# Time-decay context attention, then top-2 expert adapters with residuals

A Trainium2 kernel in raw Bass, and a series of changes to it. Each change is traced through the code, then its result is given.

The kernel handles 4096 token rows in eight groups of 512, with one instruction stream per engine and hand-placed semaphores between them. For each group it normalises `x`, weighs the context by an exponential, runs decay scans, divides, adds the result to `x`, normalises again, routes to two of eight experts and adds the expert and shared adapters. Setup code stages the weights through a ring of buffers, splits them into high and low parts, and carries group 0 as far as its routing. The loop body for group `g` then runs the adapters of `g`, the attention and routing of `g + 1`, and the loads and first statistics of `g + 2`. The three slots of `xs` rotate by group, and the PSUM tensors `down_ps`, `up_ps` and `work_ps` are reused inside every body.

## The inputs

The reference program's inputs, by name, type and shape:

~~~text
x: float32 [16, 256, 512]
ctx_2048: float32 [16, 256, 512]
g_xattn: float32 [1]
g_ffn: float32 [1]
L0_xattn_time_decay: float32 [512]
L0_xattn_time_first: float32 [512]
L0_ffn_gate_w: float32 [8, 512]
L0_ffn_wd: float32 [8, 128, 512]
L0_ffn_bd: float32 [8, 128]
L0_ffn_wu: float32 [8, 512, 128]
L0_ffn_bu: float32 [8, 512]
L0_ffn_ws_d: float32 [128, 512]
L0_ffn_bs_d: float32 [128]
L0_ffn_ws_u: float32 [512, 128]
L0_ffn_bs_u: float32 [512]
~~~

## The kernel

This version passes the check below.

~~~python
import numpy as np
import concourse.bass as bass
from concourse import mybir
from contextlib import ExitStack
B, T, C = 16, 256, 512
NE, BOT = 8, 128
P = 128
NH = NE + 1
GT = 512
SEQS = GT // T
NG = B * T // GT
NT = GT // P
NC = C // P
XS = 3
GATE = NC * NE
KB = 3 * NE + 3
SLOT = T + 1
EPS = 1e-5
O_ID = 0
O_BD = O_ID + P
O_TD = O_BD + NH
O_TF = O_TD + NC
O_GX = O_TF + NC
O_GF = O_GX + 1
O_IOTA = O_GF + 1
O_LOROW = O_IOTA + NE
O_HISIGN = O_LOROW + 1
O_SEL = O_HISIGN + 1
O_GW = O_SEL + NE
N_SMALL = O_GW + GATE
NW = NH * NC * BOT // C
RING = 4
def build(nc, x, ctx, smalls, bias_rows, w_down, w_up, out):
    F32, F32R, U32 = mybir.dt.float32, mybir.dt.float32r, mybir.dt.uint32
    ACT = mybir.ActivationFunctionType
    ALU = mybir.AluOpType
    x_d = x.rearrange("(g t p) c -> g t p c", t=NT, p=P)
    ctx_d = ctx.rearrange("(g t p) c -> g t p c", t=NT, p=P)
    out_d = out.rearrange("(g t p) c -> g t p c", t=NT, p=P)
    stack = ExitStack()
    with stack:
        def sb(name, shape, dt=F32):
            return stack.enter_context(nc.sbuf_tensor(name, shape, dt))
        def ps(name, shape):
            return stack.enter_context(nc.psum_tensor(name, shape, F32))
        def sem(name):
            return stack.enter_context(nc.semaphore(name))
        wd_hi = sb("wd_hi", [P, GATE + NH * NC * BOT], F32R)
        wd_lo = sb("wd_lo", [P, GATE + NH * NC * BOT], F32R)
        wu_hi = sb("wu_hi", [P, NH, C], F32R)
        wu_lo = sb("wu_lo", [P, NH, C], F32R)
        h_hi = sb("h_hi", [P, NH, GT], F32R)
        h_lo = sb("h_lo", [P, NH, GT], F32R)
        n_hi = sb("n_hi", [P, NC, GT], F32R)
        n_lo = sb("n_lo", [P, NC, GT], F32R)
        xs = sb("xs", [P, XS, NT, C])
        pk = sb("pk", [P, NT, C])
        cv = sb("cv", [P, NT, C])
        nd = sb("nd", [P, NC, 2, SEQS, SLOT])
        gl = sb("gl", [P, 2, GT])
        combT = sb("combT", [KB, GT], F32R)
        bias_r = sb("bias_r", [KB, C], F32R)
        sm = sb("sm", [P, N_SMALL])
        sel = sb("sel", [KB, NE], F32R)
        decay = sb("decay", [P, NC])
        s_old = sb("s_old", [P, NC])
        s_new = sb("s_new", [P, NC])
        tmp4 = sb("tmp4", [P, NC])
        tg = sb("tg", [P, 4])
        bn = sb("bn", [P, NT, 6])
        mv1 = sb("mv1", [P, NT, 2])
        ve1 = sb("ve1", [P, NT])
        rs1 = sb("rs1", [P, NT])
        nm1 = sb("nm1", [P, NT])
        bn2 = sb("bn2", [P, NT, 6])
        mv2 = sb("mv2", [P, NT, 2])
        ve2 = sb("ve2", [P, NT])
        rs2 = sb("rs2", [P, NT])
        nm2 = sb("nm2", [P, NT])
        mhalf = sb("mhalf", [P, NT])
        lg = sb("lg", [P, NT, NE])
        top = sb("top", [P, NT, 8])
        topi = sb("topi", [P, NT, 8], U32)
        gap = sb("gap", [P, NT])
        th = sb("th", [P, NT])
        wt = sb("wt", [P, 2, NT])
        oh = sb("oh", [P, 2, NT, NE])
        comb = sb("comb", [P, NT, KB], F32R)
        down_ps = ps("down_ps", [P, 2, GT])
        up_ps = ps("up_ps", [P, 2, C])
        work_ps = ps("work_ps", [P, 4, C])
        ident = sm[:, O_ID:O_ID + P]
        ident_k = sm[0:NE, O_ID:O_ID + NE]
        recip = cv
        bias_raw = xs[0:KB, 2, NT - 1, :]
        logit_sb = gl[0:NE, 1, :]
        def stage(n):
            return gl[:, 0, :] if n % RING == RING - 1 else xs[:, 2, n % RING, :]
        def down_at(i):
            return work_ps[:, 2, :] if i == NH - 1 else down_ps[:, i % 2, :]
        def normed(t):
            return nd[:, t, 1, :, 0:T]
        def normed_cols(t, c):
            s, at = c * P // T, c * P % T
            return nd[:, t, 1, s, at:at + P]
        def y_cols(c, t):
            s, at = t * P // T, t * P % T
            return nd[:, c, 0, s, at:at + P]
        def halves(ap):
            return ap.rearrange("p (s t) -> p s t", s=SEQS)
        small_in = sem("small_in")
        bias_in = sem("bias_in")
        w_in = [sem(f"w_in{n}") for n in range(RING)]
        x_in = [sem(f"x_in{t}") for t in range(NT)]
        ctx_in = [sem(f"ctx_in{t}") for t in range(NT)]
        slot_free = [sem(f"slot_free{t}") for t in range(NT)]
        w_hi = sem("w_hi")
        wd_split = sem("wd_split")
        wu_split = sem("wu_split")
        u_split = sem("u_split")
        tanh_done = sem("tanh_done")
        decay_step = sem("decay_step")
        scales_done = sem("scales_done")
        tg_done = sem("tg_done")
        const_step = sem("const_step")
        bn1_step = sem("bn1_step")
        ve1_done = sem("ve1_done")
        rs1_done = sem("rs1_done")
        nm1_done = sem("nm1_done")
        p_done = sem("p_done")
        pv_done = sem("pv_done")
        t_done = sem("t_done")
        sc_done = sem("sc_done")
        scan_done = sem("scan_done")
        nd_done = sem("nd_done")
        ln_done = sem("ln_done")
        r0_done = sem("r0_done")
        dr_done = sem("dr_done")
        r1_done = sem("r1_done")
        y_done = sem("y_done")
        yT_done = sem("yT_done")
        x1_done = sem("x1_done")
        bn2_step = sem("bn2_step")
        ve2_done = sem("ve2_done")
        rs2_done = sem("rs2_done")
        nm2_done = sem("nm2_done")
        hn_done = sem("hn_done")
        hT_done = sem("hT_done")
        n_hi_done = sem("n_hi_done")
        n_lo_done = sem("n_lo_done")
        logit_done = sem("logit_done")
        logit_out = sem("logit_out")
        lgT_done = sem("lgT_done")
        gate_step = sem("gate_step")
        th_done = sem("th_done")
        combT_ps = sem("combT_ps")
        combT_sb = sem("combT_sb")
        cb_done = sem("cb_done")
        down_done = sem("down_done")
        gelu_done = sem("gelu_done")
        mult_done = sem("mult_done")
        h_hi_done = sem("h_hi_done")
        h_lo_done = sem("h_lo_done")
        up_done = sem("up_done")
        fin_done = sem("fin_done")
        GS = 20
        CONSTS = 10
        block = stack.enter_context(nc.Block())
        def early(eng, value):
            if not isinstance(value, int):
                eng.compute_val(value)
            return value
        def over_groups(eng, body):
            with eng.Fori(0, NG // XS) as turn:
                for j in range(XS):
                    body(turn * XS + j, j, True, True)
            body(NG - 2, (NG - 2) % XS, True, False)
            body(NG - 1, (NG - 1) % XS, False, False)
        @block.sync
        def _(sp):
            def load_x(g, slot, t):
                sp.dma_start(xs[:, slot, t, :], x_d[g, t, :, :]).then_inc(x_in[t], 16)
            def load_ctx(g, t):
                sp.dma_start(cv[:, t, :], ctx_d[g, t, :, :]).then_inc(ctx_in[t], 16)
            def load_weights(n):
                if n >= RING:
                    m = n - RING
                    if m < NW:
                        sp.wait_ge(wd_split, m + 1)
                    else:
                        sp.wait_ge(wu_split, m - NW + 1)
                src = w_down[:, n * C:(n + 1) * C] if n < NW else w_up[:, (n - NW) * C:(n - NW + 1) * C]
                sp.dma_start(stage(n), src).then_inc(w_in[n % RING], 16)
            for t in range(NT):
                load_x(0, 0, t)
            sp.dma_start(sm[:, :], smalls).then_inc(small_in, 16)
            for t in range(NT):
                load_ctx(0, t)
            sp.dma_start(bias_raw, bias_rows).then_inc(bias_in, 16)
            for n in range(NW):
                load_weights(n)
            for t in range(NT):
                load_x(1, 1, t)
            for n in range(NW, 2 * NW):
                load_weights(n)
            for t in range(NT):
                sp.wait_ge(y_done, t + 1)
                load_ctx(1, t)
            sp.wait_ge(wu_split, NW)
            sp.wait_ge(const_step, CONSTS)
            for t in range(NT):
                sp.sem_inc(slot_free[t], 16)
            def body(g, slot, more, ahead):
                if ahead:
                    free, loaded = early(sp, g * 16 + 16), early(sp, g * 16 + 32)
                    for t in range(NT):
                        sp.wait_ge(slot_free[t], free)
                        sp.wait_ge(x_in[t], loaded)
                        load_x(g + 2, (slot + 2) % XS, t)
                    for t in range(NT):
                        sp.wait_ge(y_done, g * NC + NC + t + 1)
                        load_ctx(g + 2, t)
                for t in range(NT):
                    sp.wait_ge(fin_done, g * NT + t + 1)
                    sp.dma_start(out_d[g, t, :, :], xs[:, slot, t, :]).then_inc(slot_free[t], 16)
            over_groups(sp, body)
            for t in range(NT):
                sp.wait_ge(slot_free[t], NG * 16 + 16)
        @block.tensor
        def _(pe):
            def transpose_chunk(G, c, first=False):
                pe.wait_ge(p_done, G * NT + NT)
                pe.wait_ge(pv_done, G * NT + NT)
                if c < 2 and not first:
                    pe.wait_ge(n_hi_done, G * NC)
                    pe.wait_ge(n_lo_done, G * NC)
                    pe.wait_ge(gate_step, G * GS - GS + 5)
                if c >= 2:
                    pe.wait_ge(nd_done, G * NC + c - 1)
                pair = 2 * (c % 2)
                for s, src in enumerate((cv, pk)):
                    for t in range(NT):
                        last = nc.tensor.transpose(work_ps[:, pair + s, t * P:(t + 1) * P],
                                                   src[:, t, c * P:(c + 1) * P], ident)
                last.then_inc(t_done, 1)
            def transpose_y(G):
                pe.wait_ge(y_done, G * NC + NC)
                pe.wait_ge(gelu_done, G * NH)
                for t in range(NT):
                    for c in range(NC):
                        last = nc.tensor.transpose(work_ps[:, t, c * P:(c + 1) * P], y_cols(c, t), ident)
                    last.then_inc(yT_done, 1)
            def transpose_normed(G):
                pe.wait_ge(hn_done, G * NT + NT)
                for c in range(NC):
                    for t in range(NT):
                        last = nc.tensor.transpose(work_ps[:, c, t * P:(t + 1) * P], normed_cols(t, c), ident)
                    last.then_inc(hT_done, 1)
            def gate(G):
                pe.wait_ge(n_hi_done, G * NC + NC)
                pe.wait_ge(n_lo_done, G * NC + NC)
                k = 0
                for w, n in ((wd_hi, n_hi), (wd_hi, n_lo), (wd_lo, n_hi)):
                    for c in range(NC):
                        last = nc.tensor.matmul(work_ps[:, 3, :], w[:, c * NE:c * NE + P], n[:, c, :],
                                                start=(k == 0), stop=(k == 3 * NC - 1))
                        k += 1
                last.then_inc(logit_done, 1)
                copied = early(pe, G + 1)
                pe.wait_ge(small_in, 16)
                pe.wait_ge(logit_out, copied)
                for t in range(NT):
                    last = nc.tensor.transpose(work_ps[:, 3, t * NE:(t + 1) * NE],
                                               logit_sb[:, t * P:(t + 1) * P], ident_k)
                last.then_inc(lgT_done, 1)
            def down(g, i, more):
                if i == 0:
                    pe.wait_ge(n_hi_done, g * NC + NC)
                    pe.wait_ge(n_lo_done, g * NC + NC)
                if i == NH - 1:
                    if more:
                        pe.wait_ge(nd_done, g * NC + 2 * NC)
                elif i >= 2:
                    pe.wait_ge(gelu_done, g * NH + i - 1)
                k = 0
                for w, n in ((wd_hi, n_hi), (wd_hi, n_lo), (wd_lo, n_hi)):
                    for c in range(NC):
                        at = GATE + (i * NC + c) * BOT
                        last = nc.tensor.matmul(down_at(i), w[:, at:at + BOT], n[:, c, :],
                                                start=(k == 0), stop=(k == 3 * NC - 1))
                        k += 1
                last.then_inc(down_done, 1)
            def comb_transpose(g):
                pe.wait_ge(gate_step, g * GS + GS)
                for t in range(NT):
                    last = nc.tensor.transpose(up_ps[0:KB, 1, t * P:(t + 1) * P],
                                               comb[:, t, :].bitcast(F32), ident)
                last.then_inc(combT_ps, 1)
            def comb_spread(g, i):
                if i <= 2:
                    pe.wait_ge(combT_sb, g + 1)
                else:
                    pe.wait_ge(mult_done, g * NH + i - 1)
                nc.tensor.matmul(up_ps[:, (i + 1) % 2, :], sel[:, i - 1:i].to_broadcast([KB, P]), combT[:, :],
                                 start=True, stop=True).then_inc(cb_done, 1)
            def up(g, t):
                if t < 2:
                    pe.wait_ge(mult_done, g * NH + NH - 1 + t)
                else:
                    pe.wait_ge(fin_done, g * NT + t - 1)
                cols = slice(t * P, (t + 1) * P)
                nc.tensor.matmul(up_ps[:, t % 2, :], combT[:, cols], bias_r[:, :], start=True, stop=False)
                for i in range(NH):
                    if t == 0:
                        pe.wait_ge(h_hi_done, g * NH + i + 1)
                        pe.wait_ge(h_lo_done, g * NH + i + 1)
                    for k, (h, w) in enumerate(((h_hi, wu_hi), (h_hi, wu_lo), (h_lo, wu_hi))):
                        last = nc.tensor.matmul(up_ps[:, t % 2, :], h[:, i, cols], w[:, i, :],
                                                start=False, stop=(i == NH - 1 and k == 2))
                last.then_inc(up_done, 1)
            pe.wait_ge(small_in, 16)
            for c in range(NC):
                transpose_chunk(0, c, first=True)
            transpose_y(0)
            transpose_normed(0)
            pe.wait_ge(wd_split, NW)
            pe.wait_ge(const_step, CONSTS)
            gate(0)
            def body(g, slot, more, ahead):
                for i in range(NH):
                    down(g, i, more)
                    if more and i in (0, 1, 2, 4):
                        transpose_chunk(g + 1, (0, 1, 2, None, 3)[i])
                    if i == 0:
                        comb_transpose(g)
                    else:
                        comb_spread(g, i)
                up(g, 0)
                if more:
                    transpose_y(g + 1)
                up(g, 1)
                up(g, 2)
                if more:
                    transpose_normed(g + 1)
                up(g, 3)
                if more:
                    gate(g + 1)
            pe.wait_ge(wu_split, NW)
            over_groups(pe, body)
        @block.scalar
        def _(act):
            def exp_k(G, slot, t):
                act.wait_ge(nm1_done, G + 1)
                act.wait_ge(t_done, G * NC)
                nc.scalar.activation(pk[:, t, :], xs[:, slot, t, :], ACT.Exp, bias=nm1[:, t:t + 1],
                                     scale=rs1[:, t:t + 1]).then_inc(p_done, 1)
            def scan_copy(G, c):
                act.wait_ge(t_done, G * NC + c + 1)
                act.wait_ge(hT_done, G * NC)
                pair = 2 * (c % 2)
                nc.scalar.activation(nd[:, c, :, :, 1:SLOT],
                                     work_ps[:, pair:pair + 2, :].rearrange("p k (s t) -> p k s t", s=SEQS),
                                     ACT.Copy, scale=s_old[:, c:c + 1]).then_inc(sc_done, 1)
            def first_reciprocals(G):
                for c in range(NC):
                    act.wait_ge(nd_done, G * NC + c + 1)
                    act.wait_ge(t_done, G * NC + NC)
                    nc.scalar.activation(halves(recip[:, c, :]), nd[:, c, 1, :, 0:T], ACT.Ln).then_inc(ln_done, 1)
                for c in range(NC):
                    act.wait_ge(ln_done, G * NC + c + 1)
                    nc.scalar.activation(recip[:, c, :], recip[:, c, :], ACT.Exp, scale=-1.0).then_inc(r0_done, 1)
            def norm(G, slot, t):
                act.wait_ge(nm2_done, 2 * G + t // 2 + 1)
                act.wait_ge(y_done, G * NC + NC)
                nc.scalar.activation(normed(t), halves(xs[:, slot, t, :]), ACT.Identity, bias=nm2[:, t:t + 1],
                                     scale=rs2[:, t:t + 1]).then_inc(hn_done, 1)
            def norm_hi(G, c):
                act.wait_ge(hT_done, G * NC + c + 1)
                act.wait_ge(down_done, G * NH)
                nc.scalar.activation(n_hi[:, c, :], work_ps[:, c, :], ACT.Copy).then_inc(n_hi_done, 1)
            def gate_act(G):
                act.wait_ge(logit_done, G + 1)
                act.wait_ge(h_lo_done, G * NH)
                nc.scalar.activation(logit_sb, work_ps[0:NE, 3, :], ACT.Copy).then_inc(logit_out, 1)
                act.wait_ge(gate_step, G * GS + 6)
                nc.scalar.activation(th[:, :], gap[:, :], ACT.Tanh, scale=0.5).then_inc(th_done, 1)
            def comb_copy(g):
                act.wait_ge(combT_ps, g + 1)
                nc.scalar.activation(combT[:, :], up_ps[0:KB, 1, :], ACT.Copy).then_inc(combT_sb, 1)
            def gelu(g, i):
                act.wait_ge(down_done, g * NH + i + 1)
                if i == 1:
                    act.wait_ge(lgT_done, g + 1)
                if i >= 2:
                    act.wait_ge(h_lo_done, g * NH + i - 1)
                nc.scalar.activation(gl[:, i % 2, :], down_at(i), ACT.Gelu,
                                     bias=sm[:, O_BD + i:O_BD + i + 1]).then_inc(gelu_done, 1)
            def block_hi(g, i):
                act.wait_ge(mult_done, g * NH + i + 1)
                nc.scalar.activation(h_hi[:, i, :], gl[:, i % 2, :], ACT.Copy).then_inc(h_hi_done, 1)
            def weight_hi(n):
                act.wait_ge(w_in[n % RING], 16 * (n // RING + 1))
                dst = wd_hi[:, GATE + n * C:GATE + (n + 1) * C] if n < NW else wu_hi[:, n - NW, :]
                nc.scalar.activation(dst, stage(n), ACT.Copy).then_inc(w_hi, 1)
            def second_half(G, slot):
                for t in range(NT):
                    norm(G, slot, t)
                for c in range(NC):
                    norm_hi(G, c)
                gate_act(G)
            act.wait_ge(small_in, 16)
            nc.scalar.activation(th[:, 0:2], sm[:, O_GX:O_GX + 2], ACT.Tanh).then_inc(tanh_done, 1)
            nc.scalar.activation(tmp4[:, :], sm[:, O_TD:O_TD + NC], ACT.Exp).then_inc(decay_step, 1)
            act.wait_ge(decay_step, 1)
            nc.scalar.activation(decay[:, :], tmp4[:, :], ACT.Exp, scale=-1.0).then_inc(decay_step, 1)
            act.wait_ge(u_split, 2)
            nc.scalar.activation(s_old[:, :], s_old[:, :], ACT.Exp, scale=-1.0).then_inc(scales_done, 1)
            nc.scalar.activation(s_new[:, :], s_new[:, :], ACT.Exp).then_inc(scales_done, 1)
            for t in range(NT):
                exp_k(0, 0, t)
            act.wait_ge(scales_done, 2)
            for c in range(NC):
                scan_copy(0, c)
                weight_hi(c)
            first_reciprocals(0)
            for n in range(NC, NW):
                weight_hi(n)
            for t in range(NT):
                exp_k(1, 1, t)
            second_half(0, 0)
            for n in range(NW, 2 * NW):
                weight_hi(n)
            act.wait_ge(wu_split, NW)
            def body(g, slot, more, ahead):
                for i in range(6):
                    gelu(g, i)
                    if i == 0:
                        comb_copy(g)
                    else:
                        block_hi(g, i - 1)
                    if more and i in (1, 2, 3, 5):
                        scan_copy(g + 1, (None, 0, 1, 2, None, 3)[i])
                block_hi(g, 5)
                if more:
                    first_reciprocals(g + 1)
                gelu(g, 6)
                gelu(g, 7)
                block_hi(g, 6)
                block_hi(g, 7)
                gelu(g, 8)
                block_hi(g, 8)
                if ahead:
                    for t in range(NT):
                        exp_k(g + 2, (slot + 2) % XS, t)
                if more:
                    second_half(g + 1, (slot + 1) % XS)
            over_groups(act, body)
        @block.vector
        def _(dve):
            V = nc.vector
            def stats1(G, slot):
                for t in range(NT):
                    dve.wait_ge(x_in[t], G * 16 + 16)
                    V.bn_stats(bn[:, t, :], xs[:, slot, t, :]).then_inc(bn1_step, 1)
                measured = early(dve, G * 2 * NT + NT)
                dve.wait_ge(x_in[0], 16)
                dve.wait_ge(bn1_step, measured)
                for t in range(NT):
                    V.bn_aggr(mv1[:, t, :], bn[:, t, :]).then_inc(bn1_step, 1)
                dve.wait_ge(bn1_step, G * 2 * NT + 2 * NT)
                V.tensor_scalar(ve1[:, :], mv1[:, :, 1], EPS, None, ALU.add).then_inc(ve1_done, 1)
            def shift1(G):
                dve.wait_ge(rs1_done, G + 1)
                dve.wait_ge(p_done, G * NT)
                V.scalar_tensor_tensor(nm1[:, :], mv1[:, :, 0], -1.0, rs1[:, :], ALU.mult,
                                       ALU.mult).then_inc(nm1_done, 1)
            def scan(G, c):
                dve.wait_ge(sc_done, G * NC + c + 1)
                V.tensor_copy(nd[:, c, :, :, 0:1], nd[:, c, :, :, 1:2]).then_inc(scan_done, 1)
                dve.wait_ge(scan_done, G * 5 * NC + 5 * c + 1)
                for k in range(2):
                    for s in range(SEQS):
                        V.tensor_tensor_scan(nd[:, c, k, s, 1:SLOT], decay[:, c:c + 1].to_broadcast([P, T]),
                                             nd[:, c, k, s, 1:SLOT], 0.0, ALU.mult, ALU.add).then_inc(scan_done, 1)
                dve.wait_ge(scan_done, G * 5 * NC + 5 * (c + 1))
                pair = 2 * (c % 2)
                V.scalar_tensor_tensor(nd[:, c, :, :, 0:T],
                                       work_ps[:, pair:pair + 2, :].rearrange("p k (s t) -> p k s t", s=SEQS),
                                       s_new[:, c:c + 1], nd[:, c, :, :, 0:T], ALU.mult,
                                       ALU.add).then_inc(nd_done, 1)
            def quotient(G, c):
                dve.wait_ge(dr_done, G * NC + c + 1)
                V.scalar_tensor_tensor(halves(recip[:, c, :]), nd[:, c, 1, :, 0:T], 2.0, halves(recip[:, c, :]),
                                       ALU.subtract, ALU.mult).then_inc(r1_done, 1)
                dve.wait_ge(r1_done, G * NC + c + 1)
                V.tensor_tensor(nd[:, c, 0, :, 0:T], nd[:, c, 0, :, 0:T], halves(recip[:, c, :]),
                                ALU.mult).then_inc(y_done, 1)
            def residual(G, slot, t):
                dve.wait_ge(yT_done, G * NT + t + 1)
                V.scalar_tensor_tensor(xs[:, slot, t, :], work_ps[:, t, :], tg[:, 0:1], xs[:, slot, t, :],
                                       ALU.mult, ALU.add).then_inc(x1_done, 1)
                dve.wait_ge(x1_done, G * NT + t + 1)
                V.bn_stats(bn2[:, t, :], xs[:, slot, t, :]).then_inc(bn2_step, 1)
            def stats2(G, pair):
                measured = early(dve, G * 2 * NT + 4 * pair + 2)
                dve.wait_ge(x_in[0], 16)
                dve.wait_ge(bn2_step, measured)
                for t in (2 * pair, 2 * pair + 1):
                    V.bn_aggr(mv2[:, t, :], bn2[:, t, :]).then_inc(bn2_step, 1)
                dve.wait_ge(bn2_step, G * 2 * NT + 4 * pair + 4)
                at = slice(2 * pair, 2 * pair + 2)
                V.tensor_scalar(ve2[:, at], mv2[:, at, 1], EPS, None, ALU.add).then_inc(ve2_done, 1)
            def shift2(G, pair):
                dve.wait_ge(rs2_done, 2 * G + pair + 1)
                dve.wait_ge(hn_done, G * NT)
                at = slice(2 * pair, 2 * pair + 2)
                V.scalar_tensor_tensor(nm2[:, at], mv2[:, at, 0], -1.0, rs2[:, at], ALU.mult,
                                       ALU.mult).then_inc(nm2_done, 1)
            def norm_lo(G, c):
                dve.wait_ge(n_hi_done, G * NC + c + 1)
                V.tensor_tensor(n_lo[:, c, :], work_ps[:, c, :], n_hi[:, c, :].bitcast(F32),
                                ALU.subtract).then_inc(n_lo_done, 1)
            def routing(G):
                base = G * GS
                dve.wait_ge(lgT_done, G + 1)
                V.tensor_copy(lg[:, :, :], work_ps[:, 3, 0:NT * NE].rearrange("p (t e) -> p t e", t=NT)) \
                    .then_inc(gate_step, 1)
                for t in range(NT):
                    V.max(top[:, t, :], work_ps[:, 3, t * NE:(t + 1) * NE]).then_inc(gate_step, 1)
                dve.wait_ge(gate_step, base + 5)
                V.tensor_tensor(gap[:, :], top[:, :, 0], top[:, :, 1], ALU.subtract).then_inc(gate_step, 1)
                for t in range(NT):
                    V.max_index(topi[:, t, :], top[:, t, :], lg[:, t, :]).then_inc(gate_step, 1)
                dve.wait_ge(gate_step, base + 10)
                for k in range(2):
                    V.tensor_tensor(oh[:, k, :, :],
                                    sm[:, O_IOTA:O_IOTA + NE].unsqueeze(1).to_broadcast([P, NT, NE]),
                                    topi[:, :, k:k + 1].to_broadcast([P, NT, NE]), ALU.is_equal) \
                        .then_inc(gate_step, 1)
                dve.wait_ge(th_done, G + 1)
                V.tensor_scalar(wt[:, 0, :], th[:, :], tg[:, 2:3], tg[:, 2:3], ALU.mult, ALU.add) \
                    .then_inc(gate_step, 1)
                V.tensor_scalar(wt[:, 1, :], th[:, :], tg[:, 3:4], tg[:, 2:3], ALU.mult, ALU.add) \
                    .then_inc(gate_step, 1)
                dve.wait_ge(gate_step, base + 14)
                for k in range(2):
                    V.tensor_tensor(oh[:, k, :, :], oh[:, k, :, :],
                                    wt[:, k, :].unsqueeze(2).to_broadcast([P, NT, NE]), ALU.mult) \
                        .then_inc(gate_step, 1)
                dve.wait_ge(gate_step, base + 16)
                V.tensor_tensor(lg[:, :, :], oh[:, 0, :, :], oh[:, 1, :, :], ALU.add).then_inc(gate_step, 1)
                dve.wait_ge(gate_step, base + 17)
                dve.wait_ge(combT_ps, G)
                V.tensor_copy(comb[:, :, 0:NE], lg[:, :, :]).then_inc(gate_step, 1)
                V.tensor_copy(comb[:, :, 2 * NE:3 * NE], lg[:, :, :]).then_inc(gate_step, 1)
                dve.wait_ge(gate_step, base + 18)
                V.tensor_tensor(comb[:, :, NE:2 * NE], lg[:, :, :], comb[:, :, 0:NE].bitcast(F32),
                                ALU.subtract).then_inc(gate_step, 1)
            def mult(g, i):
                dve.wait_ge(gelu_done, g * NH + i + 1)
                if i == 0:
                    V.tensor_scalar(gl[:, 0, :], gl[:, 0, :], tg[:, 1:2], None, ALU.mult).then_inc(mult_done, 1)
                else:
                    dve.wait_ge(cb_done, g * NE + i)
                    V.tensor_tensor(gl[:, i % 2, :], up_ps[:, (i + 1) % 2, :], gl[:, i % 2, :],
                                    ALU.mult).then_inc(mult_done, 1)
            def finish(g, slot, t):
                dve.wait_ge(up_done, g * NT + t + 1)
                V.tensor_tensor(xs[:, slot, t, :], up_ps[:, t % 2, :], xs[:, slot, t, :],
                                ALU.add).then_inc(fin_done, 1)
            V.memset(mhalf[:, :], -0.5).then_inc(const_step, 1)
            stats1(0, 0)
            dve.wait_ge(small_in, 16)
            V.tensor_scalar(s_old[:, :], sm[:, O_TF:O_TF + NC], 0.0, None, ALU.max).then_inc(u_split, 1)
            V.tensor_scalar(s_new[:, :], sm[:, O_TF:O_TF + NC], 0.0, None, ALU.min).then_inc(u_split, 1)
            shift1(0)
            dve.wait_ge(tanh_done, 1)
            for k, (col, f) in enumerate(((0, -1.0), (1, 1.0), (1, 0.5), (1, -0.5))):
                V.tensor_scalar(tg[:, k:k + 1], th[:, col:col + 1], f, None, ALU.mult).then_inc(tg_done, 1)
            dve.wait_ge(tg_done, 4)
            for col in (3 * NE, 3 * NE + 2):
                V.tensor_copy(comb[:, :, col], tg[:, 1:2].to_broadcast([P, NT])).then_inc(const_step, 1)
            dve.wait_ge(const_step, 3)
            V.tensor_tensor(comb[:, :, 3 * NE + 1], tg[:, 1:2].to_broadcast([P, NT]),
                            comb[:, :, 3 * NE].bitcast(F32), ALU.subtract).then_inc(const_step, 1)
            V.tensor_copy(sel[:, :], sm[0:KB, O_SEL:O_SEL + NE]).then_inc(const_step, 1)
            V.tensor_copy(wd_hi[:, 0:GATE], sm[:, O_GW:O_GW + GATE]).then_inc(const_step, 1)
            dve.wait_ge(const_step, 6)
            V.tensor_tensor(wd_lo[:, 0:GATE], sm[:, O_GW:O_GW + GATE], wd_hi[:, 0:GATE].bitcast(F32),
                            ALU.subtract).then_inc(const_step, 1)
            dve.wait_ge(decay_step, 2)
            dve.wait_ge(scales_done, 2)
            for c in range(NC):
                scan(0, c)
            dve.wait_ge(bias_in, 16)
            V.tensor_copy(bias_r[:, :], bias_raw).then_inc(const_step, 1)
            dve.wait_ge(const_step, 8)
            V.tensor_scalar(bias_raw, bias_raw, sm[0:KB, O_LOROW:O_LOROW + 1], None, ALU.mult) \
                .then_inc(const_step, 1)
            dve.wait_ge(const_step, 9)
            V.scalar_tensor_tensor(bias_r[:, :], bias_r[:, :].bitcast(F32), sm[0:KB, O_HISIGN:O_HISIGN + 1],
                                   bias_raw, ALU.mult, ALU.add).then_inc(const_step, 1)
            for c in range(NC):
                quotient(0, c)
            stats1(1, 1)
            shift1(1)
            for pair in range(2):
                residual(0, 0, 2 * pair)
                residual(0, 0, 2 * pair + 1)
                stats2(0, pair)
            shift2(0, 0)
            shift2(0, 1)
            for c in range(NC):
                norm_lo(0, c)
            routing(0)
            for n in range(NW):
                dve.wait_ge(w_hi, NW + n + 1)
                V.tensor_tensor(wu_lo[:, n, :], stage(NW + n), wu_hi[:, n, :].bitcast(F32),
                                ALU.subtract).then_inc(wu_split, 1)
            def body(g, slot, more, ahead):
                G, slot1 = g + 1, (slot + 1) % XS
                mult(g, 0)
                if more:
                    scan(G, 0)
                mult(g, 1)
                if more:
                    scan(G, 1)
                mult(g, 2)
                if more:
                    scan(G, 2)
                mult(g, 3)
                if ahead:
                    stats1(g + 2, (slot + 2) % XS)
                mult(g, 4)
                if more:
                    scan(G, 3)
                mult(g, 5)
                if ahead:
                    shift1(g + 2)
                if more:
                    quotient(G, 0)
                    quotient(G, 1)
                mult(g, 6)
                if more:
                    quotient(G, 2)
                mult(g, 7)
                if more:
                    quotient(G, 3)
                mult(g, 8)
                finish(g, slot, 0)
                if more:
                    residual(G, slot1, 0)
                    residual(G, slot1, 1)
                    stats2(G, 0)
                    residual(G, slot1, 2)
                    shift2(G, 0)
                    residual(G, slot1, 3)
                    stats2(G, 1)
                finish(g, slot, 1)
                if more:
                    shift2(G, 1)
                finish(g, slot, 2)
                if more:
                    for c in range(NC):
                        norm_lo(G, c)
                finish(g, slot, 3)
                if more:
                    routing(G)
            over_groups(dve, body)
        @block.gpsimd
        def _(pool):
            Q = nc.gpsimd
            def rstd1(G):
                pool.wait_ge(ve1_done, G + 1)
                pool.wait_ge(p_done, G * NT)
                Q.tensor_tensor(rs1[:, :], ve1[:, :], mhalf[:, :], ALU.pow).then_inc(rs1_done, 1)
            def rstd2(G, pair):
                pool.wait_ge(ve2_done, 2 * G + pair + 1)
                pool.wait_ge(hn_done, G * NT)
                at = slice(2 * pair, 2 * pair + 2)
                Q.tensor_tensor(rs2[:, at], ve2[:, at], mhalf[:, at], ALU.pow).then_inc(rs2_done, 1)
            def weigh_ctx(G, t):
                pool.wait_ge(p_done, G * NT + t + 1)
                pool.wait_ge(ctx_in[t], G * 16 + 16)
                Q.tensor_tensor(cv[:, t, :], cv[:, t, :], pk[:, t, :], ALU.mult).then_inc(pv_done, 1)
            def den_times_recip(G, c):
                pool.wait_ge(r0_done, G * NC + c + 1)
                Q.tensor_tensor(nd[:, c, 1, :, 0:T], nd[:, c, 1, :, 0:T], halves(recip[:, c, :]),
                                ALU.mult).then_inc(dr_done, 1)
            def block_lo(g, i):
                pool.wait_ge(h_hi_done, g * NH + i + 1)
                Q.tensor_tensor(h_lo[:, i, :], gl[:, i % 2, :], h_hi[:, i, :].bitcast(F32),
                                ALU.subtract).then_inc(h_lo_done, 1)
            def weight_lo(n):
                pool.wait_ge(w_hi, n + 1)
                at = slice(GATE + n * C, GATE + (n + 1) * C)
                Q.tensor_tensor(wd_lo[:, at], stage(n), wd_hi[:, at].bitcast(F32), ALU.subtract).then_inc(wd_split, 1)
            pool.wait_ge(const_step, 1)
            rstd1(0)
            for t in range(NT):
                weigh_ctx(0, t)
            for n in range(4):
                weight_lo(n)
            for c in range(NC):
                den_times_recip(0, c)
            for n in range(4, NW):
                weight_lo(n)
            rstd1(1)
            rstd2(0, 0)
            rstd2(0, 1)
            for t in range(NT):
                weigh_ctx(1, t)
            def body(g, slot, more, ahead):
                for i in range(6):
                    block_lo(g, i)
                    if i == 4 and ahead:
                        rstd1(g + 2)
                if more:
                    for c in range(NC):
                        den_times_recip(g + 1, c)
                for i in range(6, NH):
                    block_lo(g, i)
                if more:
                    if ahead:
                        weigh_ctx(g + 2, 0)
                        weigh_ctx(g + 2, 1)
                    rstd2(g + 1, 0)
                    rstd2(g + 1, 1)
                    if ahead:
                        weigh_ctx(g + 2, 2)
                        weigh_ctx(g + 2, 3)
            over_groups(pool, body)
def kernel(x, ctx_2048, g_xattn, g_ffn, L0_xattn_time_decay, L0_xattn_time_first, L0_ffn_gate_w, L0_ffn_wd,
           L0_ffn_bd, L0_ffn_wu, L0_ffn_bu, L0_ffn_ws_d, L0_ffn_bs_d, L0_ffn_ws_u, L0_ffn_bs_u):
    import concourse.bacc as bacc
    from concourse.bass_utils import run_bass_kernel_spmd
    def a(v):
        return np.asarray(v)
    wd_all = np.concatenate([a(L0_ffn_ws_d)[None], a(L0_ffn_wd)])
    w_down = np.ascontiguousarray(wd_all.reshape(NH, BOT, NC, P).transpose(3, 0, 2, 1).reshape(P, NH * NC * BOT))
    wu_all = np.concatenate([a(L0_ffn_ws_u)[None], a(L0_ffn_wu)])
    w_up = np.ascontiguousarray(wu_all.transpose(2, 0, 1).reshape(P, NH * C))
    smalls = np.zeros((P, N_SMALL), np.float32)
    smalls[:, O_ID:O_ID + P] = np.eye(P, dtype=np.float32)
    smalls[:, O_BD:O_BD + NH] = np.concatenate([a(L0_ffn_bs_d)[None], a(L0_ffn_bd)]).T
    smalls[:, O_TD:O_TD + NC] = a(L0_xattn_time_decay).reshape(NC, P).T
    smalls[:, O_TF:O_TF + NC] = a(L0_xattn_time_first).reshape(NC, P).T
    smalls[:, O_GX:O_GX + 1] = a(g_xattn)
    smalls[:, O_GF:O_GF + 1] = a(g_ffn)
    smalls[:, O_IOTA:O_IOTA + NE] = np.arange(NE, dtype=np.float32)
    low = list(range(2 * NE, 3 * NE)) + [3 * NE + 2]
    smalls[low, O_LOROW] = 1.0
    smalls[:, O_HISIGN] = 1.0
    smalls[low, O_HISIGN] = -1.0
    for e in range(NE):
        smalls[[e, NE + e], O_SEL + e] = 1.0
    smalls[:, O_GW:O_GW + GATE] = a(L0_ffn_gate_w).reshape(NE, NC, P).transpose(2, 1, 0).reshape(P, GATE)
    bu, bs = a(L0_ffn_bu), a(L0_ffn_bs_u)[None]
    bias_rows = np.concatenate([bu, bu, bu, bs, bs, bs])
    nc = bacc.Bacc("TRN2", target_bir_lowering=False, num_devices=1)
    arrays = {"x": a(x).reshape(B * T, C), "ctx": a(ctx_2048).reshape(B * T, C), "smalls": smalls,
              "bias_rows": bias_rows, "w_down": w_down, "w_up": w_up}
    aps = [nc.dram_tensor(name, v.shape, mybir.dt.from_np(v.dtype), kind="ExternalInput").ap()
           for name, v in arrays.items()]
    out = nc.dram_tensor("out", (B * T, C), mybir.dt.float32, kind="ExternalOutput").ap()
    build(nc, *aps, out)
    r = run_bass_kernel_spmd(nc, [arrays], core_ids=[0])
    return r.results[0]["out"].reshape(B, T, C)
~~~

## The check

Each version is built for the chip and then run in the instruction-level simulator with its race detector on. The run must end, and the outputs must be finite and agree with the reference within bounds. A version can fail by a data race (a PSUM bank conflict among them), a semaphore race, a deadlock, NaN or inf, wrong values, a read of memory that it has not written, or a refusal by the build. The simulator fills memory that was never written with NaN and refuses most reads of bytes that still belong to an earlier tile.

## Change 1, to the kernel above

~~~diff
--- before.py
+++ after.py
@@ -280,7 +280,9 @@
                 if i == NH - 1:
                     if more:
                         pe.wait_ge(nd_done, g * NC + 2 * NC)
-                elif i >= 2:
+                elif i < 2:
+                    pe.wait_ge(gelu_done, g * NH)
+                else:
                     pe.wait_ge(gelu_done, g * NH + i - 1)
                 k = 0
                 for w, n in ((wd_hi, n_hi), (wd_hi, n_lo), (wd_lo, n_hi)):
@@ -292,6 +294,7 @@
                 last.then_inc(down_done, 1)
             def comb_transpose(g):
                 pe.wait_ge(gate_step, g * GS + GS)
+                pe.wait_ge(fin_done, g * NT)
                 for t in range(NT):
                     last = nc.tensor.transpose(up_ps[0:KB, 1, t * P:(t + 1) * P],
                                                comb[:, t, :].bitcast(F32), ident)
@@ -299,6 +302,7 @@
             def comb_spread(g, i):
                 if i <= 2:
                     pe.wait_ge(combT_sb, g + 1)
+                    pe.wait_ge(fin_done, g * NT)
                 else:
                     pe.wait_ge(mult_done, g * NH + i - 1)
                 nc.tensor.matmul(up_ps[:, (i + 1) % 2, :], sel[:, i - 1:i].to_broadcast([KB, P]), combT[:, :],
@@ -386,17 +390,20 @@
                 nc.scalar.activation(th[:, :], gap[:, :], ACT.Tanh, scale=0.5).then_inc(th_done, 1)
             def comb_copy(g):
                 act.wait_ge(combT_ps, g + 1)
+                act.wait_ge(up_done, g * NT)
                 nc.scalar.activation(combT[:, :], up_ps[0:KB, 1, :], ACT.Copy).then_inc(combT_sb, 1)
             def gelu(g, i):
                 act.wait_ge(down_done, g * NH + i + 1)
-                if i == 1:
+                if i < 2:
+                    act.wait_ge(h_lo_done, g * NH)
                     act.wait_ge(lgT_done, g + 1)
-                if i >= 2:
+                else:
                     act.wait_ge(h_lo_done, g * NH + i - 1)
                 nc.scalar.activation(gl[:, i % 2, :], down_at(i), ACT.Gelu,
                                      bias=sm[:, O_BD + i:O_BD + i + 1]).then_inc(gelu_done, 1)
             def block_hi(g, i):
                 act.wait_ge(mult_done, g * NH + i + 1)
+                act.wait_ge(up_done, g * NT)
                 nc.scalar.activation(h_hi[:, i, :], gl[:, i % 2, :], ACT.Copy).then_inc(h_hi_done, 1)
             def weight_hi(n):
                 act.wait_ge(w_in[n % RING], 16 * (n // RING + 1))
~~~

The change adds waits on `gelu_done`, `fin_done`, `up_done`, `h_lo_done` and `lgT_done` to `down`, `comb_transpose`, `comb_spread`, `comb_copy`, `gelu` and `block_hi`. Two things are to be checked: whether every instruction that raises `fin_done` to `g * NT` can run without waiting for `comb_transpose(g)`, and whether `lgT_done` reaches `g + 1` without the tensor engine first needing `gelu(g, 0)`.

`fin_done` gains one per `finish(g - 1, slot, t)`, so four calls carry it to `g * NT`. Each waits for `up_done`, raised by `up(g - 1, t)`, and all four `up` calls stand in the tensor engine's body for `g - 1`, ahead of `comb_transpose(g)`. The vector work between the finishes needs `transpose_y(g)`, `transpose_normed(g)` and the scalar engine's `second_half(g)`, which stand in that same earlier body. No circle passes through `comb_transpose(g)`; group 0 waits for 0.

`lgT_done` reaches `g + 1` in `gate(g)`, placed ahead of `down(g, 0)`. That function needs `n_hi_done`, `n_lo_done` and `logit_out`, the last from `gate_act(g)`, which stands ahead of `gelu(g, 0)`. `gate_act(g)` already waits for `gate_step` at `G * GS + 6`, and `routing(g)` raises that only after `lgT_done`. The new wait is met on arrival.

The other counts, `gelu_done` and `h_lo_done` at `g * NH` and `up_done` at `g * NT`, name work of groups before `g` only, which stands in earlier bodies. No wait is removed, so no ordering is lost.

Verdict: it passes the check.

Result: the version passed the check.

## Change 2, on top of change 1

~~~diff
--- before.py
+++ after.py
@@ -113,7 +113,7 @@
         w_in = [sem(f"w_in{n}") for n in range(RING)]
         x_in = [sem(f"x_in{t}") for t in range(NT)]
         ctx_in = [sem(f"ctx_in{t}") for t in range(NT)]
-        slot_free = [sem(f"slot_free{t}") for t in range(NT)]
+        out_done = [sem(f"out_done{t}") for t in range(NT)]
         w_hi = sem("w_hi")
         wd_split = sem("wd_split")
         wu_split = sem("wu_split")
@@ -208,13 +208,11 @@
                 load_ctx(1, t)
             sp.wait_ge(wu_split, NW)
             sp.wait_ge(const_step, CONSTS)
-            for t in range(NT):
-                sp.sem_inc(slot_free[t], 16)
             def body(g, slot, more, ahead):
                 if ahead:
-                    free, loaded = early(sp, g * 16 + 16), early(sp, g * 16 + 32)
+                    stored, loaded = early(sp, g * 16), early(sp, g * 16 + 32)
                     for t in range(NT):
-                        sp.wait_ge(slot_free[t], free)
+                        sp.wait_ge(out_done[t], stored)
                         sp.wait_ge(x_in[t], loaded)
                         load_x(g + 2, (slot + 2) % XS, t)
                     for t in range(NT):
@@ -222,10 +220,10 @@
                         load_ctx(g + 2, t)
                 for t in range(NT):
                     sp.wait_ge(fin_done, g * NT + t + 1)
-                    sp.dma_start(out_d[g, t, :, :], xs[:, slot, t, :]).then_inc(slot_free[t], 16)
+                    sp.dma_start(out_d[g, t, :, :], xs[:, slot, t, :]).then_inc(out_done[t], 16)
             over_groups(sp, body)
             for t in range(NT):
-                sp.wait_ge(slot_free[t], NG * 16 + 16)
+                sp.wait_ge(out_done[t], NG * 16)
         @block.tensor
         def _(pe):
             def transpose_chunk(G, c, first=False):
~~~

The change replaces `slot_free` with `out_done`, removes the initial increment of 16, and lowers each awaited count by 16. Two things are to be checked: whether `out_done[t]` at `g * 16` means that the store of group `g - 1` from slot `(slot + 2) % XS` has finished, and whether at group 0 the waits on `wu_split` and `const_step` cover every earlier use of `xs[:, 2]`.

Each store of tile `t` adds 16 to `out_done[t]`. When the body of `g` reaches its wait, the sync engine has issued the stores of groups 0 to `g - 1` and not yet that of `g`, so the count cannot exceed `g * 16`. The Trainium skill's DMA page says that only the full count means landed data; here the full count covers every store issued. Slot `(slot + 2) % XS` is `(g + 2) % 3`, which is `(g - 1) % 3`, the slot whose store the count includes.

At group 0 the wait is for 0, and slot 2 has held staged weights in tiles 0 to 2 and `bias_raw` in tile 3. `wu_split` at 9 follows `w_hi` at 18, so all scalar reads and vector subtractions are over. The loads of blocks 4 to 12 waited for `wd_split` 1 to 9, covering the Pool reads. `const_step` reaches 10 with the final `bias_r` instruction, the last reader of `bias_raw`. Both waits stand ahead of the body, so `load_x(2, 2, t)` overwrites nothing live. The closing wait, `NG * 16`, equals eight stores.

Verdict: it passes the check.

Result: the version passed the check.

## Change 3, on top of change 2

~~~diff
--- before.py
+++ after.py
@@ -29,7 +29,7 @@
 O_GW = O_SEL + NE
 N_SMALL = O_GW + GATE
 NW = NH * NC * BOT // C
-RING = 4
+RING = 5
 def build(nc, x, ctx, smalls, bias_rows, w_down, w_up, out):
     F32, F32R, U32 = mybir.dt.float32, mybir.dt.float32r, mybir.dt.uint32
     ACT = mybir.ActivationFunctionType
@@ -94,8 +94,6 @@
         recip = cv
         bias_raw = xs[0:KB, 2, NT - 1, :]
         logit_sb = gl[0:NE, 1, :]
-        def stage(n):
-            return gl[:, 0, :] if n % RING == RING - 1 else xs[:, 2, n % RING, :]
         def down_at(i):
             return work_ps[:, 2, :] if i == NH - 1 else down_ps[:, i % 2, :]
         def normed(t):
@@ -182,6 +180,8 @@
                 sp.dma_start(xs[:, slot, t, :], x_d[g, t, :, :]).then_inc(x_in[t], 16)
             def load_ctx(g, t):
                 sp.dma_start(cv[:, t, :], ctx_d[g, t, :, :]).then_inc(ctx_in[t], 16)
+            def stage(n):
+                return gl[:, n, :] if n < 2 else xs[:, 2, n - 2, :]
             def load_weights(n):
                 if n >= RING:
                     m = n - RING
@@ -190,7 +190,7 @@
                     else:
                         sp.wait_ge(wu_split, m - NW + 1)
                 src = w_down[:, n * C:(n + 1) * C] if n < NW else w_up[:, (n - NW) * C:(n - NW + 1) * C]
-                sp.dma_start(stage(n), src).then_inc(w_in[n % RING], 16)
+                sp.dma_start(stage(n % RING), src).then_inc(w_in[n % RING], 16)
             for t in range(NT):
                 load_x(0, 0, t)
             sp.dma_start(sm[:, :], smalls).then_inc(small_in, 16)
@@ -405,8 +405,9 @@
                 nc.scalar.activation(h_hi[:, i, :], gl[:, i % 2, :], ACT.Copy).then_inc(h_hi_done, 1)
             def weight_hi(n):
                 act.wait_ge(w_in[n % RING], 16 * (n // RING + 1))
+                src = gl[:, n % RING, :] if n % RING < 2 else xs[:, 2, n % RING - 2, :]
                 dst = wd_hi[:, GATE + n * C:GATE + (n + 1) * C] if n < NW else wu_hi[:, n - NW, :]
-                nc.scalar.activation(dst, stage(n), ACT.Copy).then_inc(w_hi, 1)
+                nc.scalar.activation(dst, src, ACT.Copy).then_inc(w_hi, 1)
             def second_half(G, slot):
                 for t in range(NT):
                     norm(G, slot, t)
@@ -435,7 +436,6 @@
             second_half(0, 0)
             for n in range(NW, 2 * NW):
                 weight_hi(n)
-            act.wait_ge(wu_split, NW)
             def body(g, slot, more, ahead):
                 for i in range(6):
                     gelu(g, i)
@@ -620,7 +620,8 @@
             routing(0)
             for n in range(NW):
                 dve.wait_ge(w_hi, NW + n + 1)
-                V.tensor_tensor(wu_lo[:, n, :], stage(NW + n), wu_hi[:, n, :].bitcast(F32),
+                src = gl[:, (NW + n) % RING, :] if (NW + n) % RING < 2 else xs[:, 2, (NW + n) % RING - 2, :]
+                V.tensor_tensor(wu_lo[:, n, :], src, wu_hi[:, n, :].bitcast(F32),
                                 ALU.subtract).then_inc(wu_split, 1)
             def body(g, slot, more, ahead):
                 G, slot1 = g + 1, (slot + 1) % XS
@@ -698,8 +699,9 @@
                                 ALU.subtract).then_inc(h_lo_done, 1)
             def weight_lo(n):
                 pool.wait_ge(w_hi, n + 1)
+                src = gl[:, n % RING, :] if n % RING < 2 else xs[:, 2, n % RING - 2, :]
                 at = slice(GATE + n * C, GATE + (n + 1) * C)
-                Q.tensor_tensor(wd_lo[:, at], stage(n), wd_hi[:, at].bitcast(F32), ALU.subtract).then_inc(wd_split, 1)
+                Q.tensor_tensor(wd_lo[:, at], src, wd_hi[:, at].bitcast(F32), ALU.subtract).then_inc(wd_split, 1)
             pool.wait_ge(const_step, 1)
             rstd1(0)
             for t in range(NT):
~~~

The change stages weights in five buffers, two in `gl` and three in `xs[:, 2]`, and drops the scalar engine's wait on `wu_split`. Two things are to be checked: whether `gelu` in group 0 writes `gl` only after the `wu_lo` subtractions have read it, and whether no staged block is live in `gl[:, 1, :]` while `gate_act(0)` and `gate(0)` use `logit_sb`.

`pe.wait_ge(wu_split, NW)` still stands ahead of the tensor engine's loop. `gelu(0, 0)` waits for `down_done` at 1, which `down(0, 0)` raises behind that line. All nine `wu_lo` subtractions have then read their blocks, so the first place holds.

`logit_sb` is `gl[0:NE, 1, :]`, and `stage(1)` is `gl[:, 1, :]`, which takes blocks 1, 6, 11 and 16. For block 11, `m` is 6, so its load waits only for `wd_split` at 7; neither it nor loads 9 and 10 wait for `logit_out` or `lgT_done`. The tensor engine needs `wd_split` at 9 before `gate(0)`, so the condition of load 11 is met before `gate_act(0)` can run.

The scalar engine issues `weight_hi(4)` to `weight_hi(8)`, then `second_half(0, 0)`, then `weight_hi(9)` onward. At `gate_act(0)` it has waited for `w_in[1]` at 32, for block 6; block 11 brings 48. The copy into rows 0 to 7 and the load of block 11 write the same bytes unordered. On a chip, too, `weight_hi(11)` can read logits as weights, or the gate transposes weights as logits: a data race.

Verdict: it fails with a data race.

Result: the version failed with a data race.

~~~text
RaceCondition: Single-core race (core 0)
WRITE(gl) without proper synchronization with prior op WRITE(gl) that updates w_in1 to 48, but this WRITE only waited on w_in1 >= 32. The prior op is SDMA packets on HWDGE queue of SP (qSPDynamicHW) engines 0,1,2,3,4,5,6,7,8,9,10,11,12,13,14,15 (#25 on engine 0).
Prior Instruction I-84 :  SP DMACopy wait:S[wd_split]>=7 out=[dt.float32@gl_set+512:[[1024, 128], [1, 512]]] in=[dt.float32@w_up_set+1024:[[4608, 128], [1, 512]]] queue=qSPDynamicHW mode=Copy oob_is_err=True cce_op=AluOpType.bypass single_packet=False ant_dge_precooked=True  update:S[w_in1]+=16
Current Instruction I-2521 : ACT Activation wait:S[h_lo_done]>=0 out=[dt.float32@gl_set+512:[[1024, 8], [1, 512]]] in=[dt.float32@work_ps_set+1536:[[2048, 8], [1, 512]], 0, 1, 0] func=ActivationFunctionType.Copy  update:S[logit_out]++1
~~~

## Change 4, on top of change 2

~~~diff
--- before.py
+++ after.py
@@ -271,20 +271,20 @@
                     last = nc.tensor.transpose(work_ps[:, 3, t * NE:(t + 1) * NE],
                                                logit_sb[:, t * P:(t + 1) * P], ident_k)
                 last.then_inc(lgT_done, 1)
-            def down(g, i, more):
+            def down(g, i, more, between=None):
                 if i == 0:
-                    pe.wait_ge(n_hi_done, g * NC + NC)
-                    pe.wait_ge(n_lo_done, g * NC + NC)
+                    pe.wait_ge(n_hi_done, g * NT + NT)
+                    pe.wait_ge(n_lo_done, g * NT + NT)
                 if i == NH - 1:
                     if more:
                         pe.wait_ge(nd_done, g * NC + 2 * NC)
-                elif i < 2:
-                    pe.wait_ge(gelu_done, g * NH)
-                else:
+                elif i >= 2:
                     pe.wait_ge(gelu_done, g * NH + i - 1)
                 k = 0
                 for w, n in ((wd_hi, n_hi), (wd_hi, n_lo), (wd_lo, n_hi)):
                     for c in range(NC):
+                        if k == 3 * NC // 2 and between:
+                            between()
                         at = GATE + (i * NC + c) * BOT
                         last = nc.tensor.matmul(down_at(i), w[:, at:at + BOT], n[:, c, :],
                                                 start=(k == 0), stop=(k == 3 * NC - 1))
~~~

The change counts `n_hi_done` and `n_lo_done` by `NT` in `down`, drops the `gelu_done` wait for its first two blocks, and adds an unused hook `between`. Two things are to be checked: whether the awaited counts cover all `NC` chunks of `n_hi` and `n_lo`, and whether `gelu` of the previous group has read both `down_ps` banks before `down(g, 0)` and `down(g, 1)` write them.

`C // P` and `GT // P` are both 4, so `NC` equals `NT` and `g * NT + NT` is `4 * g + 4`. `norm_hi(g, c)` and `norm_lo(g, c)` each raise their semaphore once for each of four chunks, giving four per group. The awaited counts therefore need all four chunks of `n_hi` and `n_lo` of group `g`.

The last writers of `down_ps` in a group are blocks 6 and 7, into banks 0 and 1; block 8 goes to `work_ps[:, 2, :]`. Their readers are `gelu(g - 1, 6)` and `gelu(g - 1, 7)`. In the tensor body of `g - 1`, `transpose_y(g)` waits for `gelu_done` at `g * NH`, that is all nine activations of group `g - 1`. That wait precedes its transposes, and `down(g, 0)` and `down(g, 1)` stand behind them. The Trainium skill's tensor page says that matmuls start and complete in program order, so both banks have been read. In group 0 the dropped wait was for 0.

`between` defaults to `None` and no call of `down` passes it, so the test at `k` equal to 6 is false.

Verdict: it passes the check.

Result: the version passed the check.
